# A change to a kernel

A Trainium2 kernel in raw Bass. Each change is traced through the code before it is run; then its result is given, and at the end why.

## The inputs

From the reference program:

~~~python
kernel_name = 'mk_cond_seq_d4_seqx_r4_9f18e1'
~~~

The reference program's inputs, by name, type and shape:

~~~text
x: float32 [4, 512, 512]
itok_B_17_1546: int32 [4]
itok_B_1_2: int32 [4]
_lenS: int32 [4]
L0_cond_Wq: float32 [512, 512]
L0_cond_Wk: float32 [512, 512]
L0_cond_Wv: float32 [512, 512]
L0_cond_Wp: float32 [512, 512]
L0_cond_bp: float32 [512]
L0_cond_cW1: float32 [512, 2048]
L0_cond_cb1: float32 [2048]
L0_cond_cW2: float32 [2048, 512]
L0_cond_cb2: float32 [512]
L0_cond_mW1: float32 [1024, 2048]
L0_cond_mb1: float32 [2048]
L0_cond_mW2: float32 [2048, 512]
L0_cond_mb2: float32 [512]
L1_cond_W_down: float32 [3, 512, 256]
L1_cond_b_down: float32 [3, 256]
L1_cond_W_up: float32 [3, 256, 512]
L1_cond_b_up: float32 [3, 512]
L1_cond_ln_w: float32 [3, 512]
L1_cond_ln_b: float32 [3, 512]
L2_cond_W_down: float32 [3, 512, 256]
L2_cond_b_down: float32 [3, 256]
L2_cond_W_up: float32 [3, 256, 512]
L2_cond_b_up: float32 [3, 512]
L2_cond_gamma: float32 [3, 512]
L2_cond_beta: float32 [3, 512]
L3_cond_W_down: float32 [3, 512, 256]
L3_cond_b_down: float32 [3, 256]
L3_cond_W_up: float32 [3, 256, 512]
L3_cond_b_up: float32 [3, 512]
L3_cond_gamma: float32 [3, 512]
L3_cond_beta: float32 [3, 512]
~~~

## The kernel

This version passes the check below. Parts that the changes do not touch are left out, as marked.

~~~python
from contextlib import ExitStack
import concourse.bass as bass
from concourse import mybir
F32 = mybir.dt.float32
F32R = mybir.dt.float32r
I32 = mybir.dt.int32
ALU = mybir.AluOpType
ACT = mybir.ActivationFunctionType
AX = mybir.AxisListType
P = 128
B = 4
S = 512
V = 512
H = 4 * V
KB = 256
LAYERS = 3
EXPERTS = 3
DT = V // P
MT = KB // P
HT = H // P
SCALE = V ** -0.5
EPS = 1e-5
W1 = DT * P + V
W2 = 2 * DT * P + V
NSLOT = 4
PC = 512
NPC = (DT * KB + MT * V) // PC
NPIECE = LAYERS * EXPERTS * NPC
PHASE = NPIECE // B
PSLOT = 3
BANKS = 8
KiB = 1024
def build(nc, wts, xin, bias_in, codes_in, experts_in, mlp1, mlp2, wdu_all, pp_all, gb_all,
          bup_all, out):
    ctx = ExitStack()
    with ctx:
        base = -(-nc.sbuf_base // 64) * 64
        def at(name, kib, shape, dt=F32):
            return nc.alloc_sbuf_tensor_at(name, shape, dt, offset=base + int(kib * KiB))
        def sem(name):
            return ctx.enter_context(nc.semaphore(name))
# ... lines 42 to 47 left out
        vp_w = at("vp_w", 80, [P, 2, DT, V], F32R)
        xT = at("xT", 96, [P, 2, DT, S], F32R)
        uT = at("uT", 112, [P, 2, DT, S], F32R)
        v_n = at("v_n", 128, [P, 2, DT, V], F32R)
        pT = at("pT", 144, [P, 2, DT, S], F32R)
        wp_s = at("wp_s", 144, [P, 2, DT, V], F32R)
        res = at("res", 160, [P, B, DT, S])
        w_raw4 = at("w_raw4", 160, [P, 4, DT, V])
        probs = at("probs", 192, [P, DT, S])
# ... lines 57 to 72 left out
        ident = at("ident", 206, [P, P])
        sm = at("sm", 206.5, [P, 224])
        NB_BIAS = 2 * HT + 3 * DT
# ... lines 76 to 96 left out
        feat_i = at("feat_i", 206.5 + 0.875 + 2 / 32, [P, DT], I32)
        wdu_split = nc.dram_tensor("wdu_split", (NPIECE, P, 2, PC), F32).ap()
        beta_bup = nc.dram_tensor("beta_bup", ((LAYERS - 1) * EXPERTS, V), F32).ap()
        psum = ctx.enter_context(nc.psum_tensor("psum", [P, BANKS, 512], F32))
        bank = [psum[:, i, :] for i in range(BANKS)]
        ACC = [bank[4 + d] for d in range(DT)]
        UP = bank[0:DT]
        def down_bank(u, m):
            return bank[4 + 2 * (u % 2) + m]
        def tr_bank(u, d):
            return bank[4 + 2 * ((u % 2) ^ (1 if d < 2 else 0)) + d % 2]
        def f(ap):
            return ap.bitcast(F32)
        s_w = [sem(f"weight_{n}_landed") for n in ("v", "p", "q", "k")]
        s_x = sem("x_rows_landed")
        s_small = sem("small_inputs_landed")
        s_idx = sem("experts_landed")
        s_ident = sem("identity_ready")
        s_iota = sem("iota_ready")
        s_cast = sem("codes_and_iota_cast")
        s_cbias = sem("cms_bias_ready")
        s_wp = sem("wp_hi_ready")
        s_wpl = sem("wp_split")
        bank_full = sem("bank_full")
        act_done = sem("act_done")
        dve_done = sem("dve_done")
        s_last_hi = sem("last_attention_hi_done")
        s_rmax = sem("row_max_found")
        s_nmax = sem("neg_row_max_ready")
        s_rinv = sem("row_sum_inverted")
        s_raw = [sem(f"raw_tile_landed_{i}") for i in range(NSLOT)]
# ... lines 128 to 141 left out
        y0_done = sem("y0_done")
# ... lines 143 to 165 left out
        t_up = sem("up_full")
        t_z = sem("z_summed")
        t_bn = sem("z_stats_taken")
        s_half = sem("minus_half_ready")
        t_ve = sem("var_eps_ready")
        t_mv = sem("mean_var_ready")
        t_rstd = sem("rstd_ready")
        t_nmr = sem("shift_ready")
        t_zn = sem("z_normalised")
        t_tr = sem("transposed_full")
        t_rmul = sem("row_scaled")
        t_res = sem("row_result_ready")
        t_yv = sem("y_scaled_by_vector")
        s_ident0 = sem("identity_cleared")
        s_out = sem("output_stored")
        J_WQ, J_WK, J_G, J_WV, J_X0, J_U0, J_VP, J_V0, J_S0 = (4 * i for i in range(9))
        J_LOOP = 36
        JX, JPT, JU, JPV, JV, JS = (J_LOOP + 4 * i for i in range(6))
        PER = 24
        J_PT3 = J_LOOP + 3 * PER
        J_PV3 = J_PT3 + DT
        J_END = J_PV3 + DT
        SLOTS0 = NSLOT
        PTILES = 3
        GF0 = 2
        Y0 = DT
        def w_ready(t, b, q=0):
            return (2 * HT - PTILES) * b + 4 * q + (t + 1 - PTILES)
        def nmr_count(u, i):
            return u + 1 if u < FINE else FINE + (u - FINE) * DT + i + 1
        FINE = 10
        OUT_BY = {10: ((0, 1), (2, 3)), 11: ((0, 2), (1, 3))}
        block = ctx.enter_context(nc.Block())
        @block.sync
        def _(sp):
# ... lines 201 to 206 left out
            NS = (LAYERS - 1) * EXPERTS
# ... lines 208 to 214 left out
            sp.dma_start(beta_bup, bsum[1][0:NS, :]).then_inc(s_bsum_out, 16)
            def pieces(phase):
                for c in range(PHASE + 2):
                    if c >= 2:
                        o = c - 2
                        i = o % PSLOT
                        sp.wait_ge(p_lo, phase * PHASE + (o + 1))
                        sp.dma_start(wdu_split[bass.ds(phase * PHASE + o, 1)].rearrange("o p e n -> (o p) e n"),
                                     prep[i][:, :, :]).then_inc(p_free[i], 16)
                    if c < PHASE:
                        i = c % PSLOT
                        sp.wait_ge(p_free[i], phase * (PHASE // PSLOT * 16) + 16 * (c // PSLOT + 1))
                        sp.dma_start(prep[i][:, 1, :], wdu_all[bass.ds(phase * PHASE + c, 1)]
                                     .rearrange("o p n -> (o p) n")).then_inc(p_in[i], 16)
            pieces(0)
            with sp.Fori(0, B - 1) as b:
                sp.wait_ge(bank_full, b * PER + (J_X0 + DT))
                sp.dma_start(xrows[:, :, :], xin[bass.ds(b + 1, 1)].rearrange("o p k n -> p (o k) n")).then_inc(s_x, 16)
                pieces(b + 1)
            sp.wait_ge(bank_full, J_PT3 + DT)
            for i in range(PSLOT):
                sp.wait_ge(p_free[i], 16 * (NPIECE // PSLOT + 1))
            with sp.Fori(0, B) as b:
                with sp.Fori(0, HT // NSLOT) as q:
                    for j in range(NSLOT):
                        if j == 2:
                            sp.wait_ge(bank_full, J_END)
                        sp.wait_ge(up_full, b * (2 * HT) + q * NSLOT + (j + 1))
                        sp.dma_start(raw[j][:, 0:W1], mlp1[bass.ds(q * NSLOT + j, 1)].rearrange("o p n -> (o p) n")).then_inc(s_raw[j], 16)
                with sp.Fori(0, HT // NSLOT) as q:
                    for j in range(NSLOT):
                        sp.wait_ge(up_full, b * (2 * HT) + q * NSLOT + (HT + j + 1))
                        sp.dma_start(raw[j][:, 0:W2], mlp2[bass.ds(q * NSLOT + j, 1)].rearrange("o p n -> (o p) n")).then_inc(s_raw[j], 16)
            split_sets = wdu_split.rearrange("(s c) p e n -> s c p e n", c=NPC)
            def unit_down(u):
                b = u % B
                if u >= 2:
                    sp.wait_ge(t_down, (u - 1) * MT)
                sp.dma_start(f(wd[u % 2][:, :, :, :].rearrange("p e (c k) n -> p e c (k n)", c=DT * KB // PC)),
                             split_sets[bass.ds(u // B * EXPERTS + ex[b], 1), 0:DT * KB // PC].rearrange("o c p e n -> p e (o c) n")).then_inc(t_wd[u % 2], 16)
            def unit_up(u):
                b = u % B
                if u >= 2:
                    sp.wait_ge(t_up, (u - 1) * DT)
                sp.dma_start(f(wu[u % 2][:, :, :, :]),
                             split_sets[bass.ds(u // B * EXPERTS + ex[b], 1), DT * KB // PC:NPC].rearrange("o c p e n -> p e (o c) n")).then_inc(t_wu[u % 2], 16)
            def unit_columns(u, layer, b):
                if u >= B:
                    sp.wait_ge(t_yf, (u - 4) * DT + DT)
                row = layer * EXPERTS + ex[b]
                sp.dma_start(pp[:, b, :], pp_all[bass.ds(row, 1)].rearrange("o p n -> (o p) n")).then_inc(t_pp[b], 16)
            def unit_rows(u, layer, b):
                if u >= 2:
                    sp.wait_ge(t_res, (u - 1) * DT)
                row = layer * EXPERTS + ex[b]
                sp.dma_start(bc[b % 2][:, 0, :], gb_all[bass.ds(row, 1), 0].to_broadcast([P, V])).then_inc(t_bc[b % 2], 16)
                sp.dma_start(bc[b % 2][:, 1, :], beta_bup[bass.ds(row, 1)].to_broadcast([P, V])).then_inc(t_bc[b % 2], 16)
            TOT = 2 * HT * B
# ... lines 273 to 296 left out
            for u in (8, 9):
                sp.wait_ge(t_yf, (u + 1) * DT)
                sp.dma_start(out[u % B], res[:, u % B, :, :]).then_inc(s_out, 16)
            for u in (10, 11):
                for d in range(DT):
# ... lines 302 to 304 left out
                    else:
                        sp.wait_ge(t_yv, (u - 10) * 2 + dve_d.index(d) + 1)
                    sp.dma_start(out[u % B, :, d, :], res[:, u % B, d, :]).then_inc(s_out, 16)
            sp.wait_ge(s_out, 16 * (2 + 2 * DT))
        @block.tensor
        def _(pe):
            def mm3(ps, lw, rw, first, last):
                nc.tensor.matmul(ps, lw(0), rw(0), start=first, stop=False)
                nc.tensor.matmul(ps, lw(0), rw(1), start=False, stop=False)
                return nc.tensor.matmul(ps, lw(1), rw(0), start=False, stop=last)
            def bank_wait(n):
                pe.wait_ge(dve_done, n - (BANKS - 1))
            def transposes(n, const, src, wait=None):
                for d in range(DT):
                    if const + d >= BANKS:
                        bank_wait(n + d)
                    for i in range(DT):
                        if wait and d == 0:
                            wait(i)
                        ins = nc.tensor.transpose(bank[(const + d) % BANKS][:, i * P:(i + 1) * P],
                                                  src[:, i, d * P:(d + 1) * P], ident[:, :])
                    ins.then_inc(bank_full, 1)
            def product(n, const, lhs, rhs, ready_l, ready_r):
                for m in range(DT):
                    bank_wait(n + m)
                    for k in range(DT):
                        if m == 0:
                            if ready_l is not None:
                                pe.wait_ge(dve_done, ready_l + (k + 1))
                            if ready_r is not None:
                                pe.wait_ge(dve_done, ready_r + (k + 1))
                        ins = mm3(bank[(const + m) % BANKS],
                                  lambda e: lhs[:, e, k, m * P:(m + 1) * P], lambda e: rhs[:, e, k, :],
                                  k == 0, k == DT - 1)
                    ins.then_inc(bank_full, 1)
            pe.wait_ge(s_ident, 1)
            pe.wait_ge(s_w[2], 16)
            transposes(J_WQ, J_WQ, w_raw4[:, 2, :, :])
            pe.wait_ge(s_w[3], 16)
            transposes(J_WK, J_WK, w_raw4[:, 3, :, :])
            product(J_G, J_G, wqT, wkT, J_WQ, J_WK)
            pe.wait_ge(s_w[0], 16)
            transposes(J_WV, J_WV, w_raw4[:, 0, :, :])
            pe.wait_ge(s_x, 16)
            transposes(J_X0, J_X0, xrows[:, :, :])
            product(J_U0, J_U0, g_w, xT, J_G, J_X0)
            pe.wait_ge(s_wpl, 1)
            product(J_VP, J_VP, wvT, wp_s, J_WV, None)
            product(J_V0, J_V0, xT, vp_w, None, J_VP)
            product(J_S0, J_S0, uT, xT, J_U0, None)
            with pe.Fori(0, B - 1) as b:
                n = b * PER
                pe.wait_ge(s_x, b * 16 + 32)
                transposes(n + JX, JX, xrows[:, :, :])
                for i in range(DT):
                    pe.wait_ge(dve_done, n + (JX - DT + i + 1))
                    for d in range(DT):
                        if i == 0:
                            bank_wait(n + JPT + d)
                        ins = nc.tensor.transpose(bank[(JPT + d) % BANKS][:, i * P:(i + 1) * P],
                                                  probs[:, i, d * P:(d + 1) * P], ident[:, :])
                        if i == DT - 1:
                            ins.then_inc(bank_full, 1)
                product(n + JU, JU, g_w, xT, None, n + JX)
                product(n + JPV, JPV, v_n, pT, None, n + JPT)
                product(n + JV, JV, xT, vp_w, None, None)
                product(n + JS, JS, uT, xT, n + JU, None)
            pe.wait_ge(dve_done, J_PT3)
            for d in range(DT):
                bank_wait(J_PT3 + d)
                for i in range(DT):
                    ins = nc.tensor.transpose(bank[(J_PT3 + d) % BANKS][:, i * P:(i + 1) * P],
                                              probs[:, i, d * P:(d + 1) * P], ident[:, :])
                    if d == DT - 1 and i == 0:
                        ins.then_inc(w_slot_free, SLOTS0)
                    if d == DT - 1 and i == 1:
                        ins.then_inc(up_full, SLOTS0)
                    if d == DT - 1 and i == 2:
                        ins.then_inc(y0_done, Y0)
                    if d == DT - 2 and i == 0:
                        ins.then_inc(g_lo_done, GF0)
                ins.then_inc(bank_full, 1)
            product(J_PV3, J_PV3, v_n, pT, None, J_PT3)
            pe.wait_ge(dve_done, J_END)
            with pe.Fori(0, B) as b:
                def up_a(t, width, first, last):
                    s = t % NSLOT
                    for k in range(DT):
                        ins = mm3(bank[s], lambda e: w_hl[s][:, e, k * P:(k + 1) * P],
                                  lambda e: a_all[:, bass.ds(b, 1), e, k, :].rearrange("p o n -> p (o n)"),
                                  first and k == 0, last and k == DT - 1)
                    return ins
                def up_c(t, wait=False):
                    s = t % NSLOT
                    for k in range(DT):
                        if wait:
                            pe.wait_ge(cms_lo_done, b * DT + (k + 1))
                        ins = mm3(bank[s], lambda e: w_hl[s][:, e, (DT + k) * P:(DT + k + 1) * P],
                                  lambda e: cms[:, e, k, :], False, k == DT - 1)
                    return ins
                def down(t, q, off, first=False, last=False, done=None):
                    s = t % NSLOT
                    pe.wait_ge(g_lo_done, b * (2 * HT) + q * NSLOT + (GF0 + t + 1))
                    for d in range(DT):
                        ins = mm3(ACC[d], lambda e: w_hl[s][:, e, off + d * P:off + (d + 1) * P],
                                  lambda e: g_hl[s][:, e, :], first, last)
                        if done is not None and d < DT - 1:
                            ins.then_inc(done, 1)
                        elif done is not None:
                            ins.then_inc(done, 1)
                    return ins
                def down_free(t, q, off, **kw):
                    down(t, q, off, **kw).then_inc(w_slot_free, 1)
# ... lines 418 to 423 left out
                up_a(2, W1, True, True).then_inc(up_full, 1)
                pe.wait_ge(y0_done, b * DT + Y0)
                down_free(0, 0, D1, first=True)
                pe.wait_ge(w_lo_done, w_ready(3, b))
# ... lines 428 to 459 left out
            def y0_to_rows(b):
                if b == B - 1:
                    pe.wait_ge(y0_done, Y0 + B * DT)
                for i in range(DT):
                    if b == 1:
                        pe.wait_ge(t_res_done, i + 1)
                    if b > 1:
                        pe.wait_ge(t_z, (b - 2) * DT + i + 1)
                    for d in range(DT):
                        ins = nc.tensor.transpose(UP[i][:, d * P:(d + 1) * P],
                                                  res[:, b, d, i * P:(i + 1) * P], ident[:, :])
                    ins.then_inc(t_rows_full, 1)
            def t_down_mm(u, b):
                pe.wait_ge(t_wd[u % 2], 16 * (u // 2 + 1))
                for m in range(MT):
# ... lines 475 to 480 left out
                    for k in range(DT):
# ... lines 482 to 485 left out
                        ins = mm3(down_bank(u, m), lambda e: wd[b % 2][:, e, k, m * P:(m + 1) * P],
                                  lambda e: yT[b][:, e, k, :], k == 0, k == DT - 1)
                    ins.then_inc(t_down, 1)
            def t_up_mm(u, b):
                pe.wait_ge(t_wu[u % 2], 16 * (u // 2 + 1))
                for i in range(DT):
# ... lines 492 to 495 left out
                    for k in range(MT):
                        if i == 0:
                            pe.wait_ge(t_hlo, u * MT + (k + 1))
                        ins = mm3(UP[i], lambda e: h_hl[b % 2][:, e, k, i * P:(i + 1) * P],
                                  lambda e: wu[b % 2][:, e, k, :], k == 0, k == MT - 1)
                    ins.then_inc(t_up, 1)
            def t_transpose(u, b):
                for d in range(DT):
                    if u == 11:
                        if d < 2:
                            pe.wait_ge(t_yv, d + 1)
                        else:
                            pe.wait_ge(t_yf, 10 * DT + d - 1)
                    elif u == 10 and d >= 2:
                        pe.wait_ge(t_yf, (u - 1) * DT + d - 1)
                    elif d >= 2:
                        pe.wait_ge(t_hf, (u + 2) * MT + d - 1)
                    elif u:
                        pe.wait_ge(t_yf, (u - 1) * DT + d + 3)
                    else:
                        pe.wait_ge(t_hf, MT + d + 1)
                    for i in range(DT):
                        if d == 0:
                            pe.wait_ge(t_zn, u * DT + (i + 1))
                        ins = nc.tensor.transpose(tr_bank(u, d)[:, i * P:(i + 1) * P],
                                                  z[b % 2][:, i, d * P:(d + 1) * P], ident[:, :])
                    ins.then_inc(t_tr, 1)
            y0_to_rows(0)
            for s in range(14):
                if s < 12:
                    t_down_mm(s, s % B)
                if s == 0:
                    y0_to_rows(1)
                if 1 <= s < 13:
                    t_up_mm(s - 1, (s - 1) % B)
                if 1 <= s < 3:
                    y0_to_rows(s + 1)
                if 2 <= s:
                    t_transpose(s - 2, (s - 2) % B)
        @block.scalar
        def _(act):
            def hi_jobs(n, const, dst, keep=None, scale=None, after=None):
                for m in range(DT):
                    act.wait_ge(bank_full, n + (m + 1))
                    src = bank[(const + m) % BANKS]
                    if keep is not None:
                        nc.scalar.copy(keep(m), src)
                    if scale is None:
                        nc.scalar.copy(dst(m), src).then_inc(act_done, 1)
                    else:
                        nc.scalar.activation(dst(m), src, ACT.Identity, scale=scale).then_inc(act_done, 1)
                    if after is not None:
                        after(m)
            def piece_hi(phase, c):
                i = c % PSLOT
                act.wait_ge(p_in[i], phase * (PHASE // PSLOT * 16) + 16 * (c // PSLOT + 1))
                nc.scalar.copy(prep[i][:, 0, :].bitcast(F32R), prep[i][:, 1, :]).then_inc(p_hi, 1)
            def exp_jobs(n, const):
                for m in range(DT):
                    act.wait_ge(s_nmax, n_s(n, m))
                    nc.scalar.activation(probs[:, m, :], bank[(const + m) % BANKS], ACT.Exp,
                                         bias=negmax[:, m:m + 1], accum_out=rowsum[:, m:m + 1]).then_inc(act_done, 1)
            def n_s(seq, m):
                return seq * DT + (m + 1)
            hi_jobs(J_WQ, J_WQ, lambda m: wqT[:, 0, m, :])
            hi_jobs(J_WK, J_WK, lambda m: wkT[:, 0, m, :])
            hi_jobs(J_G, J_G, lambda m: g_w[:, 0, m, :])
            hi_jobs(J_WV, J_WV, lambda m: wvT[:, 0, m, :])
            hi_jobs(J_X0, J_X0, lambda m: xT[:, 0, m, :], keep=lambda m: res[:, 0, m, :])
            act.wait_ge(s_w[1], 16)
            nc.scalar.copy(wp_s[:, 0, :, :], w_raw4[:, 1, :, :]).then_inc(s_wp, 1)
            hi_jobs(J_U0, J_U0, lambda m: uT[:, 0, m, :], scale=SCALE, after=lambda m: piece_hi(0, m))
            hi_jobs(J_VP, J_VP, lambda m: vp_w[:, 0, m, :], after=lambda m: piece_hi(0, DT + m))
            piece_hi(0, 2 * DT)
            hi_jobs(J_V0, J_V0, lambda m: v_n[:, 0, m, :])
            act.wait_ge(s_bsum_out, 16)
            exp_jobs(0, J_S0)
            act.wait_ge(s_small, 32)
            def attn_jobs(n, const, b, after):
                for m in range(DT):
                    act.wait_ge(bank_full, n + (m + 1))
                    dst = a_all[:, bass.ds(b, 1), 0, m, :].rearrange("p o n -> p (o n)")
                    nc.scalar.activation(dst, bank[(const + m) % BANKS], ACT.Identity,
                                         bias=bp[:, m:m + 1]).then_inc(act_done, 1)
                    after(m)
            with act.Fori(0, B - 1) as b:
                n = b * PER
                hi_jobs(n + JX, JX, lambda m: xT[:, 0, m, :],
                        keep=lambda m: res[:, bass.ds(b + 1, 1), m, :].rearrange("p o n -> p (o n)"))
                hi_jobs(n + JPT, JPT, lambda m: pT[:, 0, m, :])
                hi_jobs(n + JU, JU, lambda m: uT[:, 0, m, :], scale=SCALE, after=lambda m: piece_hi(b + 1, m))
                attn_jobs(n + JPV, JPV, b, lambda m: piece_hi(b + 1, DT + m))
                piece_hi(b + 1, 2 * DT)
                hi_jobs(n + JV, JV, lambda m: v_n[:, 0, m, :])
                exp_jobs(b + 1, JS)
            hi_jobs(J_PT3, J_PT3, lambda m: pT[:, 0, m, :])
            with act.Fori(0, B) as b:
                def gelu(t, q, bias_ap):
                    s = t % NSLOT
                    act.wait_ge(up_full, b * (2 * HT) + q * NSLOT + (SLOTS0 + t + 1))
                    act.wait_ge(g_lo_done, b * (2 * HT) + q * NSLOT + (GF0 + t - 1))
                    nc.scalar.activation(gf[t % 2][:, :], bank[s], ACT.Gelu, bias=bias_ap).then_inc(gelu_done, 1)
                    act.wait_ge(gelu_done, b * (2 * HT) + q * NSLOT + (t + 1))
                    nc.scalar.copy(g_hl[s][:, 0, :], gf[t % 2][:, :]).then_inc(g_hi_done, 1)
                def w_hi(t, q, width, n):
                    s = t % NSLOT
                    act.wait_ge(s_raw[s], (b * (2 * HT // NSLOT) + q + (n + 1)) * 16)
                    act.wait_ge(w_slot_free, b * (2 * HT) + q * NSLOT + (t + 1))
                    nc.scalar.copy(w_hl[s][:, 0, 0:width], raw[s][:, 0:width]).then_inc(w_hi_done, 1)
                for t in range(PTILES):
                    w_hi(t, 0, W1, 0)
# ... lines 607 to 613 left out
                for d in range(DT):
                    act.wait_ge(w_slot_free, b * (2 * HT) + (SLOTS0 + HT))
                    nc.scalar.activation(cms[:, 0, d, :], ACC[d], ACT.Identity,
                                         bias=cbias[:, bass.ds(b, 1), d]).then_inc(cms_hi_done, 1)
                with act.Fori(0, HT // NSLOT - 1) as q:
                    for j in range(NSLOT):
# ... lines 620 to 625 left out
            TOT = 2 * HT * B
            def y0_hi(b):
                act.wait_ge(y0_done, Y0 + (b + 1) * DT)
                for d in range(DT):
                    nc.scalar.copy(yT[b][:, 0, d, :], res[:, b, d, :]).then_inc(t_y0hi, 1)
            def z_norm(u, tiles=range(DT)):
                for i in tiles:
                    act.wait_ge(t_nmr, nmr_count(u, i))
                    nc.scalar.activation(z[u % 2][:, i, :], z[u % 2][:, i, :], ACT.Identity,
                                         scale=rstd[:, u % 2, i:i + 1], bias=nmr[:, u % 2, i:i + 1]).then_inc(t_zn, 1)
            def h_gelu(u):
                for m in range(MT):
                    act.wait_ge(t_down, u * MT + m + 1)
                    if m == 0:
                        act.wait_ge(t_pp[u % B], 16 * (u // B + 1))
                    if u > 0:
                        act.wait_ge(t_hlo, (u - 1) * MT + m + 1)
                    nc.scalar.activation(hf[m][:, :], down_bank(u, m), ACT.Gelu, bias=pp[:, u % B, 8 + m:9 + m]).then_inc(t_hf, 1)
                for m in range(MT):
                    act.wait_ge(t_hf, u * MT + m + 1)
                    if u >= 2:
                        act.wait_ge(t_up, (u - 1) * DT)
                    nc.scalar.copy(h_hl[u % 2][:, 0, m, :], hf[m][:, :]).then_inc(t_hhi, 1)
            def y_scale(u, tiles=range(DT)):
                for d in tiles:
                    act.wait_ge(t_tr, u * DT + d + 1)
                    if 1 <= u < 8:
                        act.wait_ge(t_ylo, (u - 1) * DT + d + 1)
                    dst = yf[d][:, :] if u < 8 else res[:, u % B, d, :]
                    nc.scalar.activation(dst, tr_bank(u, d), ACT.Identity,
                                         scale=pp[:, u % B, d:d + 1], bias=pp[:, u % B, 4 + d:5 + d]).then_inc(t_yf, 1)
                if u < 8:
                    for d in range(DT):
                        act.wait_ge(t_yf, u * DT + d + 1)
                        nc.scalar.copy(yT[u % B][:, 0, d, :], yf[d][:, :]).then_inc(t_yhi, 1)
# ... lines 661 to 679 left out
        def _(dve):
            def lo_jobs(n, const, tile, scale=None):
                for m in range(DT):
                    dve.wait_ge(act_done, n + (m + 1))
                    src = bank[(const + m) % BANKS]
                    if scale is None:
                        nc.vector.tensor_tensor(tile[:, 1, m, :], src, f(tile[:, 0, m, :]), ALU.subtract).then_inc(dve_done, 1)
                    else:
                        nc.vector.scalar_tensor_tensor(out=tile[:, 1, m, :], in0=src, scalar=scale, in1=f(tile[:, 0, m, :]),
                                                       op0=ALU.mult, op1=ALU.subtract).then_inc(dve_done, 1)
            def softmax_jobs(n, const, seq):
                for m in range(DT):
                    dve.wait_ge(bank_full, n + (m + 1))
                    nc.vector.reduce_max(rowmax[:, m:m + 1], bank[(const + m) % BANKS], AX.X).then_inc(s_rmax, 1)
                    dve.wait_ge(s_rmax, seq * DT + (m + 1))
                    nc.vector.tensor_scalar(negmax[:, m:m + 1], rowmax[:, m:m + 1], -1.0, None, ALU.mult).then_inc(s_nmax, 1)
                for m in range(DT):
                    dve.wait_ge(act_done, n + (m + 1))
                    nc.vector.reciprocal(rowinv[:, m:m + 1], rowsum[:, m:m + 1]).then_inc(s_rinv, 1)
                    dve.wait_ge(s_rinv, seq * DT + (m + 1))
                    nc.vector.tensor_scalar(probs[:, m, :], probs[:, m, :], rowinv[:, m:m + 1], None, ALU.mult).then_inc(dve_done, 1)
            def attn_lo(n, const, b):
                for m in range(DT):
                    dve.wait_ge(act_done, n + (m + 1))
                    hi, lo = (a_all[:, bass.ds(b, 1), e, m, :].rearrange("p o n -> p (o n)") for e in range(2))
                    nc.vector.scalar_tensor_tensor(out=lo, in0=bank[(const + m) % BANKS], scalar=bp[:, m:m + 1], in1=f(hi),
                                                   op0=ALU.add, op1=ALU.subtract).then_inc(dve_done, 1)
            lo_jobs(J_WQ, J_WQ, wqT)
            lo_jobs(J_WK, J_WK, wkT)
            lo_jobs(J_G, J_G, g_w)
            dve.wait_ge(s_bsum_in, 32)
            NS = (LAYERS - 1) * EXPERTS
            nc.vector.tensor_tensor(bsum[1][0:NS, :], bsum[1][0:NS, :], bsum[0][0:NS, :], ALU.add).then_inc(s_bsum, 1)
            lo_jobs(J_WV, J_WV, wvT)
            lo_jobs(J_X0, J_X0, xT)
            dve.wait_ge(s_wp, 1)
            nc.vector.tensor_tensor(wp_s[:, 1, :, :], w_raw4[:, 1, :, :], f(wp_s[:, 0, :, :]), ALU.subtract).then_inc(s_wpl, 1)
            lo_jobs(J_U0, J_U0, uT, scale=SCALE)
            dve.wait_ge(s_small, 32)
            dve.wait_ge(s_iota, 1)
            nc.vector.tensor_copy(codes_f, codes_i[:, :]).then_inc(s_cast, 1)
            nc.vector.tensor_copy(feat_f, feat_i[:, :]).then_inc(s_cast, 1)
            dve.wait_ge(s_cast, 2)
            for b in range(B):
                nc.vector.scalar_tensor_tensor(out=cbias[:, b, :], in0=feat_f, scalar=codes_f[:, b:b + 1], in1=cb2,
                                               op0=ALU.is_equal, op1=ALU.add).then_inc(s_cbias, 1)
            lo_jobs(J_VP, J_VP, vp_w)
            lo_jobs(J_V0, J_V0, v_n)
            softmax_jobs(J_S0, J_S0, 0)
            with dve.Fori(0, B - 1) as b:
                n = b * PER
                lo_jobs(n + JX, JX, xT)
                lo_jobs(n + JPT, JPT, pT)
                lo_jobs(n + JU, JU, uT, scale=SCALE)
                attn_lo(n + JPV, JPV, b)
                lo_jobs(n + JV, JV, v_n)
                softmax_jobs(n + JS, JS, b + 1)
            lo_jobs(J_PT3, J_PT3, pT)
            for i in range(2):
                dve.wait_ge(p_free[i], 16 * (NPIECE // PSLOT + 1))
            for m in range(DT):
                dve.wait_ge(bank_full, J_PV3 + m + 1)
                src = bank[(J_PV3 + m) % BANKS]
                nc.vector.tensor_scalar(a_all[:, B - 1, 0, m, :], src, bp[:, m:m + 1], None, ALU.add).then_inc(s_last_hi, 1)
                dve.wait_ge(s_last_hi, m + 1)
                nc.vector.scalar_tensor_tensor(out=a_all[:, B - 1, 1, m, :], in0=src, scalar=bp[:, m:m + 1], in1=f(a_all[:, B - 1, 0, m, :]),
                                               op0=ALU.add, op1=ALU.subtract).then_inc(dve_done, 1)
            with dve.Fori(0, B) as b:
                def seq_res(d):
                    return res[:, bass.ds(b, 1), d, :].rearrange("p o n -> p (o n)")
                def g_lo(t, q):
                    s = t % NSLOT
                    dve.wait_ge(g_hi_done, b * (2 * HT) + q * NSLOT + (t + 1))
                    nc.vector.tensor_tensor(g_hl[s][:, 1, :], gf[t % 2][:, :], f(g_hl[s][:, 0, :]), ALU.subtract).then_inc(g_lo_done, 1)
                def w_lo(t, q, width):
                    s = t % NSLOT
                    dve.wait_ge(w_hi_done, b * (2 * HT) + q * NSLOT + (t + 1))
                    nc.vector.tensor_tensor(w_hl[s][:, 1, 0:width], raw[s][:, 0:width], f(w_hl[s][:, 0, 0:width]), ALU.subtract).then_inc(w_lo_done, 1)
                with dve.Fori(0, HT // NSLOT - 1) as q:
                    for j in range(NSLOT):
                        g_lo(j, q)
                        w_lo(j + 3, q, W1)
# ... lines 762 to 764 left out
                for d in range(DT):
                    dve.wait_ge(cms_hi_done, b * DT + (d + 1))
                    nc.vector.scalar_tensor_tensor(out=cms[:, 1, d, :], in0=ACC[d], scalar=cbias[:, bass.ds(b, 1), d],
                                                   in1=f(cms[:, 0, d, :]), op0=ALU.add, op1=ALU.subtract).then_inc(cms_lo_done, 1)
                for d in range(DT):
                    nc.vector.scalar_tensor_tensor(out=seq_res(d), in0=ACC[d], scalar=cbias[:, bass.ds(b, 1), d],
                                                   in1=seq_res(d), op0=ALU.add, op1=ALU.add).then_inc(cms_added, 1)
                with dve.Fori(0, HT // NSLOT - 1) as q:
                    for j in range(NSLOT):
# ... lines 774 to 779 left out
                for d in range(DT):
                    dve.wait_ge(w_slot_free, b * (2 * HT) + (SLOTS0 + 2 * HT))
                    nc.vector.scalar_tensor_tensor(out=seq_res(d), in0=ACC[d], scalar=mb2[:, d:d + 1],
                                                   in1=seq_res(d), op0=ALU.add, op1=ALU.add).then_inc(mod_added, 1)
                for d in range(DT):
                    dve.wait_ge(mod_added, b * DT + (d + 1))
                    nc.vector.tensor_scalar(seq_res(d), seq_res(d), 0.0, 1.0, ALU.max, ALU.min).then_inc(y0_done, 1)
            def y0_rows(b):
                dve.wait_ge(t_bup0, 16 * B)
                dve.wait_ge(t_y0lo, (b + 1) * DT)
                dve.wait_ge(t_rows_full, (b + 1) * DT)
                for i in range(DT):
                    nc.vector.tensor_tensor(res[:, b, i, :], UP[i], bup0[:, b, :], ALU.add).then_inc(t_res_done, 1)
            def factors(u, k, n):
                dve.wait_ge(t_rstd, nmr_count(u, k))
                nc.vector.scalar_tensor_tensor(out=nmr[:, u % 2, k:k + n], in0=mv[:, u % 2, k:k + n, 0], scalar=-1.0,
                                               in1=rstd[:, u % 2, k:k + n], op0=ALU.mult, op1=ALU.mult).then_inc(t_nmr, 1)
            def h_lo(u):
                for m in range(MT):
                    dve.wait_ge(t_hhi, u * MT + m + 1)
                    nc.vector.tensor_tensor(h_hl[u % 2][:, 1, m, :], hf[m][:, :], f(h_hl[u % 2][:, 0, m, :]), ALU.subtract).then_inc(t_hlo, 1)
            def z_stats(u):
                for i in range(DT + 2):
                    if i < DT:
# ... lines 804 to 806 left out
                        if u >= 2:
                            if u < 10:
                                dve.wait_ge(t_rmul, (u - 2) * DT + i + 1)
                            dve.wait_ge(t_tr, (u - 1) * DT)
                        nc.vector.tensor_tensor(z[u % 2][:, i, :], UP[i], res[:, u % B, i, :], ALU.add).then_inc(t_z, 1)
                    if 1 <= i < DT + 1:
                        k = i - 1
# ... lines 814 to 829 left out
            def y_lo(u):
                for d in range(DT):
                    dve.wait_ge(t_yhi, u * DT + d + 1)
                    nc.vector.tensor_tensor(yT[u % B][:, 1, d, :], yf[d][:, :], f(yT[u % B][:, 0, d, :]), ALU.subtract).then_inc(t_ylo, 1)
            def out_scale(u):
                for d in OUT_BY[u][1]:
                    dve.wait_ge(t_tr, u * DT + d + 1)
                    nc.vector.tensor_scalar(res[:, u % B, d, :], tr_bank(u, d), pp[:, u % B, d:d + 1], pp[:, u % B, 4 + d:5 + d],
                                            ALU.mult, ALU.add).then_inc(t_yv, 1)
            for s in range(13):
                if s == 0:
# ... lines 841 to 848 left out
                    y0_rows(s + 1)
                if 2 <= s < 10:
                    y_lo(s - 2)
            out_scale(10)
            out_scale(11)
        @block.gpsimd
        def _(pool):
            nc.gpsimd.memset(ident[:, :], 0.0).then_inc(s_ident0, 1)
            pool.wait_ge(s_ident0, 1)
            nc.gpsimd.affine_select(out=ident[:, :], in_=ident[:, :], compare_op=ALU.not_equal, fill=1.0, base=0,
                                    pattern=[[-1, P]], channel_multiplier=1).then_inc(s_ident, 1)
            nc.gpsimd.iota(feat_i[:, :], pattern=[[P, DT]], base=0, channel_multiplier=1).then_inc(s_iota, 1)
            nc.gpsimd.memset(mhalf, -0.5).then_inc(s_half, 1)
            for i in range(PSLOT):
                nc.gpsimd.memset(sm[:, 192 + i:193 + i], 0.0).then_inc(p_free[i], 16)
            with pool.Fori(0, B) as phase:
                for c in range(PHASE):
                    i = c % PSLOT
                    pool.wait_ge(p_hi, phase * PHASE + (c + 1))
                    nc.gpsimd.tensor_tensor(prep[i][:, 1, :], prep[i][:, 1, :], prep[i][:, 0, :], ALU.subtract).then_inc(p_lo, 1)
            with pool.Fori(0, B) as b:
                for t in range(PTILES):
                    pool.wait_ge(w_hi_done, b * (2 * HT) + (t + 1))
                    nc.gpsimd.tensor_tensor(w_hl[t][:, 1, 0:W1], raw[t][:, 0:W1], f(w_hl[t][:, 0, 0:W1]), ALU.subtract).then_inc(w_lo_pool, 1)
            for b in range(B):
                for d in range(DT):
                    pool.wait_ge(t_y0hi, b * DT + d + 1)
                    nc.gpsimd.tensor_tensor(yT[b][:, 1, d, :], res[:, b, d, :], f(yT[b][:, 0, d, :]), ALU.subtract).then_inc(t_y0lo, 1)
            pool.wait_ge(s_half, 1)
            for u in range(12):
                i2 = u % 2
                for k, n in ((0, DT),) if u < FINE else tuple((k, 1) for k in range(DT)):
                    pool.wait_ge(t_mv, u * DT + k + n)
                    if u >= 2:
                        pool.wait_ge(t_zn, (u - 2) * DT + k + n)
                    nc.gpsimd.tensor_scalar(ve[:, i2, k:k + n], mv[:, i2, k:k + n, 1], EPS, 1.0, ALU.add, ALU.mult).then_inc(t_ve, 1)
                    pool.wait_ge(t_ve, nmr_count(u, k))
                    nc.gpsimd.tensor_tensor(rstd[:, i2, k:k + n], ve[:, i2, k:k + n], mhalf[:, 0:n], ALU.pow).then_inc(t_rstd, 1)
                if u >= 8:
                    continue
                pool.wait_ge(t_bc[i2], 32 * (u // 2 + 1))
                for i in range(DT):
                    pool.wait_ge(t_zn, u * DT + i + 1)
                    nc.gpsimd.tensor_tensor(res[:, u % B, i, :], z[i2][:, i, :], bc[i2][:, 0, :], ALU.mult).then_inc(t_rmul, 1)
                    pool.wait_ge(t_rmul, u * DT + i + 1)
                    nc.gpsimd.tensor_tensor(res[:, u % B, i, :], res[:, u % B, i, :], bc[i2][:, 1, :], ALU.add).then_inc(t_res, 1)
_OUT = "out_dram"
def kernel(**inputs):
# ... lines 897 to 900 left out
    def rows(w):
        return np.ascontiguousarray(w.reshape(-1, P, w.shape[-1]).transpose(1, 0, 2))
    def cols(v):
        return v.reshape(-1, P).T
    def up_tiles(w):
        k, t = w.shape[0] // P, w.shape[1] // P
        return w.reshape(k, P, t, P).transpose(2, 1, 0, 3).reshape(t, P, k * P)
# ... lines 908 to 929 left out
    args = [nc.dram_tensor(k, v.shape, mybir.dt.from_np(v.dtype), kind="ExternalInput").ap()
            for k, v in arrays.items()]
    args.append(nc.dram_tensor(_OUT, (B, P, DT, S), F32, kind="ExternalOutput").ap())
# ... lines 933 to 937 left out
~~~

## The check

Each version is built for the chip and then run in the instruction-level simulator with its race detector on. The run must end, and the outputs must be finite and agree with the reference within bounds. A version can fail by a data race, a semaphore race, a deadlock, NaN or inf, wrong values, a read of memory that it has not written, or a refusal by the build. The simulator fills memory that was never written with NaN and refuses most reads of bytes that still belong to an earlier tile.

## Change 1, to the kernel above

~~~diff
--- before.py
+++ after.py
@@ -109,6 +109,7 @@
             return ap.bitcast(F32)
         s_w = [sem(f"weight_{n}_landed") for n in ("v", "p", "q", "k")]
         s_x = sem("x_rows_landed")
+        x_kept = sem("x_transposed_kept")
         s_small = sem("small_inputs_landed")
         s_idx = sem("experts_landed")
         s_ident = sem("identity_ready")
@@ -178,11 +179,12 @@
         t_yv = sem("y_scaled_by_vector")
         s_ident0 = sem("identity_cleared")
         s_out = sem("output_stored")
-        J_WQ, J_WK, J_G, J_WV, J_X0, J_U0, J_VP, J_V0, J_S0 = (4 * i for i in range(9))
-        J_LOOP = 36
-        JX, JPT, JU, JPV, JV, JS = (J_LOOP + 4 * i for i in range(6))
-        PER = 24
-        J_PT3 = J_LOOP + 3 * PER
+        J_WQ, J_WK, J_G, J_WV, J_X0, J_U0, J_VP, J_S0 = (DT * i for i in range(8))
+        J_LOOP = 8 * DT
+        JV, JX, JPT, JPV, JU, JS = (J_LOOP + DT * i for i in range(6))
+        PER = 6 * DT
+        J_V3 = J_LOOP + (B - 1) * PER
+        J_PT3 = J_V3 + DT
         J_PV3 = J_PT3 + DT
         J_END = J_PV3 + DT
         SLOTS0 = NSLOT
@@ -350,26 +352,19 @@
             product(J_U0, J_U0, g_w, xT, J_G, J_X0)
             pe.wait_ge(s_wpl, 1)
             product(J_VP, J_VP, wvT, wp_s, J_WV, None)
-            product(J_V0, J_V0, xT, vp_w, None, J_VP)
             product(J_S0, J_S0, uT, xT, J_U0, None)
             with pe.Fori(0, B - 1) as b:
                 n = b * PER
+                product(n + JV, JV, xT, vp_w, None, J_VP)
                 pe.wait_ge(s_x, b * 16 + 32)
                 transposes(n + JX, JX, xrows[:, :, :])
-                for i in range(DT):
-                    pe.wait_ge(dve_done, n + (JX - DT + i + 1))
-                    for d in range(DT):
-                        if i == 0:
-                            bank_wait(n + JPT + d)
-                        ins = nc.tensor.transpose(bank[(JPT + d) % BANKS][:, i * P:(i + 1) * P],
-                                                  probs[:, i, d * P:(d + 1) * P], ident[:, :])
-                        if i == DT - 1:
-                            ins.then_inc(bank_full, 1)
+                pe.wait_ge(dve_done, n + J_LOOP)
+                transposes(n + JPT, JPT, probs[:, :, :])
+                product(n + JPV, JPV, v_n, pT, n + JV, n + JPT)
                 product(n + JU, JU, g_w, xT, None, n + JX)
-                product(n + JPV, JPV, v_n, pT, None, n + JPT)
-                product(n + JV, JV, xT, vp_w, None, None)
                 product(n + JS, JS, uT, xT, n + JU, None)
-            pe.wait_ge(dve_done, J_PT3)
+            product(J_V3, J_V3, xT, vp_w, None, None)
+            pe.wait_ge(dve_done, J_V3)
             for d in range(DT):
                 bank_wait(J_PT3 + d)
                 for i in range(DT):
@@ -380,12 +375,9 @@
                     if d == DT - 1 and i == 1:
                         ins.then_inc(up_full, SLOTS0)
                     if d == DT - 1 and i == 2:
-                        ins.then_inc(y0_done, Y0)
-                    if d == DT - 2 and i == 0:
                         ins.then_inc(g_lo_done, GF0)
                 ins.then_inc(bank_full, 1)
-            product(J_PV3, J_PV3, v_n, pT, None, J_PT3)
-            pe.wait_ge(dve_done, J_END)
+            product(J_PV3, BANKS - DT, v_n, pT, J_V3, J_PT3)
             with pe.Fori(0, B) as b:
                 def up_a(t, width, first, last):
                     s = t % NSLOT
@@ -534,12 +526,10 @@
                     t_transpose(s - 2, (s - 2) % B)
         @block.scalar
         def _(act):
-            def hi_jobs(n, const, dst, keep=None, scale=None, after=None):
+            def hi_jobs(n, const, dst, scale=None, after=None):
                 for m in range(DT):
                     act.wait_ge(bank_full, n + (m + 1))
                     src = bank[(const + m) % BANKS]
-                    if keep is not None:
-                        nc.scalar.copy(keep(m), src)
                     if scale is None:
                         nc.scalar.copy(dst(m), src).then_inc(act_done, 1)
                     else:
@@ -561,13 +551,12 @@
             hi_jobs(J_WK, J_WK, lambda m: wkT[:, 0, m, :])
             hi_jobs(J_G, J_G, lambda m: g_w[:, 0, m, :])
             hi_jobs(J_WV, J_WV, lambda m: wvT[:, 0, m, :])
-            hi_jobs(J_X0, J_X0, lambda m: xT[:, 0, m, :], keep=lambda m: res[:, 0, m, :])
+            hi_jobs(J_X0, J_X0, lambda m: xT[:, 0, m, :])
             act.wait_ge(s_w[1], 16)
             nc.scalar.copy(wp_s[:, 0, :, :], w_raw4[:, 1, :, :]).then_inc(s_wp, 1)
             hi_jobs(J_U0, J_U0, lambda m: uT[:, 0, m, :], scale=SCALE, after=lambda m: piece_hi(0, m))
             hi_jobs(J_VP, J_VP, lambda m: vp_w[:, 0, m, :], after=lambda m: piece_hi(0, DT + m))
             piece_hi(0, 2 * DT)
-            hi_jobs(J_V0, J_V0, lambda m: v_n[:, 0, m, :])
             act.wait_ge(s_bsum_out, 16)
             exp_jobs(0, J_S0)
             act.wait_ge(s_small, 32)
@@ -580,14 +569,17 @@
                     after(m)
             with act.Fori(0, B - 1) as b:
                 n = b * PER
-                hi_jobs(n + JX, JX, lambda m: xT[:, 0, m, :],
-                        keep=lambda m: res[:, bass.ds(b + 1, 1), m, :].rearrange("p o n -> p (o n)"))
+                def piece(c, m):
+                    if m < PSLOT:
+                        piece_hi(b + 1, c + m)
+                hi_jobs(n + JV, JV, lambda m: v_n[:, 0, m, :], after=lambda m: piece(0, m))
+                act.wait_ge(x_kept, b * DT + DT)
+                hi_jobs(n + JX, JX, lambda m: xT[:, 0, m, :])
                 hi_jobs(n + JPT, JPT, lambda m: pT[:, 0, m, :])
-                hi_jobs(n + JU, JU, lambda m: uT[:, 0, m, :], scale=SCALE, after=lambda m: piece_hi(b + 1, m))
-                attn_jobs(n + JPV, JPV, b, lambda m: piece_hi(b + 1, DT + m))
-                piece_hi(b + 1, 2 * DT)
-                hi_jobs(n + JV, JV, lambda m: v_n[:, 0, m, :])
+                attn_jobs(n + JPV, JPV, b, lambda m: piece(PSLOT, m))
+                hi_jobs(n + JU, JU, lambda m: uT[:, 0, m, :], scale=SCALE, after=lambda m: piece(2 * PSLOT, m))
                 exp_jobs(b + 1, JS)
+            hi_jobs(J_V3, J_V3, lambda m: v_n[:, 0, m, :])
             hi_jobs(J_PT3, J_PT3, lambda m: pT[:, 0, m, :])
             with act.Fori(0, B) as b:
                 def gelu(t, q, bias_ap):
@@ -724,26 +716,26 @@
                 nc.vector.scalar_tensor_tensor(out=cbias[:, b, :], in0=feat_f, scalar=codes_f[:, b:b + 1], in1=cb2,
                                                op0=ALU.is_equal, op1=ALU.add).then_inc(s_cbias, 1)
             lo_jobs(J_VP, J_VP, vp_w)
-            lo_jobs(J_V0, J_V0, v_n)
             softmax_jobs(J_S0, J_S0, 0)
             with dve.Fori(0, B - 1) as b:
                 n = b * PER
+                lo_jobs(n + JV, JV, v_n)
                 lo_jobs(n + JX, JX, xT)
                 lo_jobs(n + JPT, JPT, pT)
+                attn_lo(n + JPV, JPV, b)
                 lo_jobs(n + JU, JU, uT, scale=SCALE)
-                attn_lo(n + JPV, JPV, b)
-                lo_jobs(n + JV, JV, v_n)
                 softmax_jobs(n + JS, JS, b + 1)
+            lo_jobs(J_V3, J_V3, v_n)
             lo_jobs(J_PT3, J_PT3, pT)
             for i in range(2):
                 dve.wait_ge(p_free[i], 16 * (NPIECE // PSLOT + 1))
             for m in range(DT):
                 dve.wait_ge(bank_full, J_PV3 + m + 1)
-                src = bank[(J_PV3 + m) % BANKS]
+                src = ACC[m]
                 nc.vector.tensor_scalar(a_all[:, B - 1, 0, m, :], src, bp[:, m:m + 1], None, ALU.add).then_inc(s_last_hi, 1)
                 dve.wait_ge(s_last_hi, m + 1)
                 nc.vector.scalar_tensor_tensor(out=a_all[:, B - 1, 1, m, :], in0=src, scalar=bp[:, m:m + 1], in1=f(a_all[:, B - 1, 0, m, :]),
-                                               op0=ALU.add, op1=ALU.subtract).then_inc(dve_done, 1)
+                                               op0=ALU.add, op1=ALU.subtract).then_inc(y0_done, 1)
             with dve.Fori(0, B) as b:
                 def seq_res(d):
                     return res[:, bass.ds(b, 1), d, :].rearrange("p o n -> p (o n)")
@@ -861,11 +853,22 @@
             nc.gpsimd.memset(mhalf, -0.5).then_inc(s_half, 1)
             for i in range(PSLOT):
                 nc.gpsimd.memset(sm[:, 192 + i:193 + i], 0.0).then_inc(p_free[i], 16)
-            with pool.Fori(0, B) as phase:
-                for c in range(PHASE):
+            def keep_x(seq, n):
+                for m in range(DT):
+                    pool.wait_ge(dve_done, n + (m + 1))
+                    nc.gpsimd.tensor_tensor(res[:, bass.ds(seq, 1), m, :].rearrange("p o n -> p (o n)"),
+                                            f(xT[:, 0, m, :]), f(xT[:, 1, m, :]), ALU.add).then_inc(x_kept, 1)
+            def piece_lo(phase, pieces):
+                for c in pieces:
                     i = c % PSLOT
                     pool.wait_ge(p_hi, phase * PHASE + (c + 1))
                     nc.gpsimd.tensor_tensor(prep[i][:, 1, :], prep[i][:, 1, :], prep[i][:, 0, :], ALU.subtract).then_inc(p_lo, 1)
+            keep_x(0, J_X0)
+            piece_lo(0, range(PHASE))
+            with pool.Fori(0, B - 1) as b:
+                piece_lo(b + 1, range(PSLOT))
+                keep_x(b + 1, b * PER + JX)
+                piece_lo(b + 1, range(PSLOT, PHASE))
             with pool.Fori(0, B) as b:
                 for t in range(PTILES):
                     pool.wait_ge(w_hi_done, b * (2 * HT) + (t + 1))
~~~

### Trace

1. Hunks in order.
 - A new semaphore `x_kept`.
 - Job numbers: J_V0 goes. WQ..S0 = 0, 4, 8, 12, 16, 20, 24, 28. J_LOOP=32; JV, JX, JPT, JPV, JU, JS = 32, 36, 40, 44, 48, 52; PER=24. J_V3=104, J_PT3=108, J_PV3=112, J_END=116.
 - PE: the V product moves to the head of each iteration, probs transposes are batched, PV comes before U, a V3 product is added, and PV3 uses banks 4..7. The PE wait on `dve_done, J_END` goes. The PE increment of `y0_done` goes, and `g_lo_done` moves to d=3, i=2.
 - ACT: `keep` copies into `res` go, jobs are reordered, a wait on `x_kept` is added, and pieces go 3+3+3.
 - DVE: same reorder. The last attention jobs read `ACC[m]` and increment `y0_done`.
 - Pool: `keep_x` writes `res` from `xT` hi+lo, and `piece_lo` is split around it.

2. Loop banks. Mod 8 the starts are JV 0, JX 4, JPT 0, JPV 4, JU 0, JS 4; S0=28 starts at 4 and VP=24 at 0. Each job therefore reuses the bank of the job eight earlier, and `bank_wait` (`dve_done >= n-7`) covers exactly that job. For b=0, JV m=0 waits for 25, which is VP job 24. For b=1, JX m=0 is job 60 and waits for 53, which is JS job 52. V3 starts at 104 (bank 0, previous user 96) and PT3 at 108 (bank 4, previous user 100). All match.

3. PV3 breaks the pattern: n=112 but const 4, so its banks 4+m were used by PT3 jobs 108+m. `bank_wait(112+m)` asks only for 105+m. Does the matmul overwrite bank 4 too soon? With m=0, `pe.wait_ge(dve_done, ready_r + (k + 1))` with ready_r=108 asks for 109 before the first write of bank 4, so job 108 has been consumed. At k=3 it asks for 112, so banks 5..7 are free before m=1. DVE reads the result from `ACC[m]`, bank 4+m, the same bank. This closes.

4. The removed wait on J_END has three duties.
 - MLP `up_a` writes banks 0..3, last held by V3 jobs 104..107. PE has already passed `dve_done >= 112`.
 - `down_free(0, 0, D1, first=True)` writes banks 4..7, still being read by DVE's last attention jobs. It stands behind `pe.wait_ge(y0_done, b * DT + Y0)`, which is 4 at b=0. DVE now makes exactly four increments, one per final lo instruction, so all reads are done. Lines 418 to 423 are left out; the printed first down follows this wait.
 - `a_all[:, 3]` is read at b=3, after that same wait. `a_all[:, 0..2]` lies under the earlier `dve_done >= 104`.

5. Later `y0_done` thresholds: at b=1 PE wants 8 = 4 + 4, and `y0_hi` wants `Y0 + (b + 1) * DT`. The seed is still 4, now from the engine that makes the later increments, so there is no mixed order. `dve_done` ends at 112; no printed wait asks for more. SP's `bank_full, J_END` is 116, and PV3 still raises `bank_full` from 112 to 116.

6. Dataflow in the loop. At the head of iteration b, `xT` holds x_b and `probs` holds sequence b.
 - V(b) reads `xT`; its first trip waits `J_VP + (k+1)` = 25..28, so `vp_w` is ready.
 - JX then overwrites `xT`. ACT waits `bank_full` for JX, issued after V on PE. The Trainium skill's tensor-engine page says MATMULs start and complete in program order, so V's reads are finished.
 - PT waits `n + J_LOOP`: at b=0 32, which is S0 fully normalised; at b=2 80, the end of JS at b=1.
 - PV waits for both JV and JPT, and writes `a_all[b]`. U and S then work on x_{b+1}. `exp_jobs` refills `probs` after S, which follows PT.
 - After b=2, V3 uses x_3, PT3 waits for 104 and PV3 gives `a_all[3]`. The values are the right ones.
 - `g_w` is now read after PV of the same iteration. Would `a_all[2]` overlap it? Their addresses are left out, so that is not determined by the printed lines.

7. `keep_x` reads. `pool.wait_ge(dve_done, n + (m + 1))` with n=J_X0 or b*24+36 is the lo job of that very tile; its hi half was awaited by DVE through `act_done`. Both are written and are fp32 views in SBUF. The output is SBUF too, so none of these operands is in PSUM, which GpSimd cannot access. hi plus residual restores x to within the rounding of the residual, far finer than an F32R value.

8. Is `xT` overwritten while Pool reads? ACT waits `x_kept, b * DT + DT` before JX: b=0 wants 4 (keep_x(0)), b=1 wants 8, b=2 wants 12. DVE's lo write follows ACT's hi by `act_done`. After keep_x(3) nobody waits for 16. Who guards the later reuse of that memory by MLP tiles? Pool then runs pieces 3..8 of phase 3. Each core works its own partitions in queue order, so a `p_lo` increment from all cores implies keep_x is finished. SP stores after `p_lo`, waits every `p_free[i]` for 208 (16 + 12*16) and only then loads `raw`. ACT's `w_hi` waits `s_raw`. Ordered.

9. `res` is at 160, under `w_raw4`. Slot 0 is the v weights, transposed as jobs 12..15 and consumed before `dve_done` 17. Slot 1 is the p weights, last read by the DVE `wp_s` lo, which precedes JX on DVE. Its `s_wpl` increment gates PE's VP product, whose DVE results (25..28) gate V and hence JX, so a semaphore chain exists as well. Slots 2 and 3 ended with jobs 0..7. MLP reads of `res` by DVE come after `p_free[0]` and `p_free[1]` reach 208, whose last stores are pieces 6 and 7 of phase 3, both after keep_x(3). This closes.

10. Deadlock search. ACT at JV takes pieces 0..2. Piece 2 needs load 2, issued by SP after store 0, which needs Pool's lo 0, in Pool's first group. At JPV, piece 5 needs store 3 and so lo 3, behind keep_x(b+1), which needs JX done on DVE; JX precedes JPV everywhere. At JU, pieces 6..8 behave alike. Phase 0: piece 2 in U0 needs Pool past keep_x(0), which needs only job 19. Counts are 9 per phase and 36 in all. No cycle.

11. SP's `xrows` reload waits `b*24+20`: at b=1 that is 44, later than the JX end at 40; at b=2 it is 68 against 64. PE wants `s_x` 32, 48, 64, which the loads give. SP can reach them, since PT does not need the next load.

12. MLP overlays. `w_slot_free` and `up_full` are still raised on PT3's d=3 transposes, now after V3 on PE, so reads of `xT` and `vp_w` are over. `v_n` and `pT` stay in use until PV3, as before. `gelu` waits for the first `up_a`, which completes after PV3; `g_lo_done` at a later transpose only delays. The addresses of `raw`, `g_hl` and `gf` are left out.

13. Forecast: no fault is found in the printed lines. The riskiest access is PV3 writing banks 4..7 straight after PT3, closed by `ready_r=J_PT3` reaching 109 before the first write. Next comes Pool's read of `xT`, closed by `x_kept` and the `p_free` chain. The remaining doubt is hidden aliasing. The version should pass.

Verdict before the run: it passes the check (chance of passing: 88 in 100).

### Result

The version passed the check.

## Why change 1 passed

A near version deadlocked:

~~~text
DeadlockException: Deadlock detected!
simulate(): machine quiescent with 15 timeline(s) still parked — deadlock:
  Core 0: SP waits for PL, PL waits for DVE, DVE waits for ACT, ACT waits for SP.
  The program has branches, so an instruction said to be still to come may never run.
  Core 0: SP is stuck at I-6036 (FusedRegOps, just before kernel.py:224): piece_lo_done (Sem147) is 9 and must be >= 10. PL I-5698 (TensorTensor, kernel.py:864) adds 1 on each pass of its loop, and PL is stuck in that loop at I-6183; 8 more instructions would add to it.
[cut]
~~~

From that version to this one:

~~~diff
--- before.py
+++ after.py
@@ -854,13 +854,20 @@
             for i in range(PSLOT):
                 nc.gpsimd.memset(sm[:, 192 + i:193 + i], 0.0).then_inc(p_free[i], 16)
-            with pool.Fori(0, B) as phase:
+            def keep_x(seq, n):
                 for m in range(DT):
-                    pool.wait_ge(dve_done, phase * PER + (J_X0 + m + 1))
-                    nc.gpsimd.tensor_tensor(res[:, bass.ds(phase, 1), m, :].rearrange("p o n -> p (o n)"),
+                    pool.wait_ge(dve_done, n + (m + 1))
+                    nc.gpsimd.tensor_tensor(res[:, bass.ds(seq, 1), m, :].rearrange("p o n -> p (o n)"),
                                             f(xT[:, 0, m, :]), f(xT[:, 1, m, :]), ALU.add).then_inc(x_kept, 1)
-                for c in range(PHASE):
+            def piece_lo(phase, pieces):
+                for c in pieces:
                     i = c % PSLOT
                     pool.wait_ge(p_hi, phase * PHASE + (c + 1))
                     nc.gpsimd.tensor_tensor(prep[i][:, 1, :], prep[i][:, 1, :], prep[i][:, 0, :], ALU.subtract).then_inc(p_lo, 1)
+            keep_x(0, J_X0)
+            piece_lo(0, range(PHASE))
+            with pool.Fori(0, B - 1) as b:
+                piece_lo(b + 1, range(PSLOT))
+                keep_x(b + 1, b * PER + JX)
+                piece_lo(b + 1, range(PSLOT, PHASE))
             with pool.Fori(0, B) as b:
                 for t in range(PTILES):
~~~

The easiest place to break is the four-engine ring around `prep`. In the first loop trip, ACT runs pieces 0, 1 and 2 of phase 1 beside the JV jobs, before JX. Piece 2 needs `p_in[2]`. SP issues that load only after storing piece 0, behind `sp.wait_ge(p_lo, phase * PHASE + (o + 1))`, which is 10.

The near version's Pool did all of `x_kept` first. At phase 1 its wait `phase * PER + (J_X0 + m + 1)` asks for 41 to 44. Even the correct JX counts, 37 to 40, lie beyond the stalled JV jobs. Pool therefore waits for DVE, DVE for ACT, ACT for SP and SP for Pool. The message prints this ring with `piece_lo_done` at 9 and needing 10.

Here `piece_lo(b + 1, range(PSLOT))` stands before `keep_x(b + 1, b * PER + JX)`, so lo pieces 0 to 2 need no JX job. Pieces 3 to 8 follow `keep_x`, and ACT asks for them only after JX. The rule comes from the code's in-order queues and waits, and the message confirms it. `act.wait_ge(x_kept, b * DT + DT)` still keeps `xT` from being overwritten before Pool has read it.

On a chip. No chip run of this version is shown, and a pass in the simulator leaves that open.

The trace in hindsight. The forecast was right. Step 10 decided it: piece 2 needs the load behind store 0, hence lo 0 "in Pool's first group". Step 8 closed the `xT` overwrite with 4, 8 and 12, and step 3 closed the bank shift of PV3 with 109. Step 6 left open whether `a_all[2]` overlaps `g_w`, and step 12 left open the addresses of `raw`, `g_hl` and `gf`; both rested on left-out lines. The simulator pass with its race detector settles those doubts for the simulator only. The near version's failure matches the ring that step 10 tested for.

To carry over. When work is added to an in-order queue that also feeds a slot ring, trace which ring pieces the other engines need before the added wait can be met, and check that those pieces stand ahead of it.
